# A change to a kernel

A Trainium2 kernel in raw Bass. Each change is traced through the code before it is run; then its result is given, and at the end why.

## The inputs

From the reference program:

~~~python
kernel_name = 'mk_seq_postln_d1_jaxref_r8_7f67aa'
~~~

The reference program's inputs, by name, type and shape:

~~~text
L0_attn_X: float32 [1, 1024, 256]
L0_attn_W_in: float32 [768, 256]
L0_attn_b_in: float32 [768]
L0_attn_W_out: float32 [256, 256]
L0_attn_b_out: float32 [256]
L0_ffn_gate_w: float32 [256, 8]
L0_ffn_fc1_w: float32 [8, 256, 256]
L0_ffn_fc1_b: float32 [8, 256]
L0_ffn_fc2_w: float32 [8, 256, 256]
L0_ffn_fc2_b: float32 [8, 256]
L0_ffn_alpha: float32 [8]
~~~

## The kernel

This version passes the check below. Parts that the changes do not touch are left out, as marked.

~~~python
from contextlib import ExitStack
import numpy as np
import concourse.bass as bass
from concourse import mybir
ALU = mybir.AluOpType
PE, DVE, SP = mybir.EngineType.PE, mybir.EngineType.DVE, mybir.EngineType.SP
BF16 = mybir.dt.bfloat16
I32 = mybir.dt.int32
ACT = mybir.ActivationFunctionType
AX_X = mybir.AxisListType.X
F32 = mybir.dt.float32
F32R = mybir.dt.float32r
P = 128
ROPE_THETA = 10000.0
LN_EPS = 1e-5
NORM_FLOOR = 1e-12
SLOT_TILES = 14
STEPS = 21
# ... lines 19 to 26 stand in the diff
                 columns, tables, expert_w, fc2_b, out, x1_rows, pair_rows):
    _, T, D = x_tok.shape
    S = T * P
    KD = D // P
    E = expert_w.shape[0]
# ... lines 32 to 35 left out
    TS = SLOT_TILES
    RT = ROUTED
    FIRST_ROUTED = T - RT
    assert (D, KD, NH, E, T) == (256, 2, 2, 8, 8)
    with ExitStack() as ctx:
        def sb(name, shape, dt=F32):
            return ctx.enter_context(nc.sbuf_tensor(name, shape, dt))
        def sem(name):
            return ctx.enter_context(nc.semaphore(name))
        ps = ctx.enter_context(nc.psum_tensor("ps", [P, 8, 512], F32))
# ... lines 46 to 53 left out
        ones = sb("ones", [P, P], F32R)
        rtok = sb("rtok", [P, 2, T, HALF])
        rT = sb("rT", [P, 2, S])
# ... lines 57 to 63 stand in the diff
        at = [0]
# ... lines 65 to 73 stand in the diff
        fT_hi = sb("fT_hi", [P, KD, S], F32R)
        fT_lo = sb("fT_lo", [P, KD, S], F32R)
        wkv_hi = sb("wkv_hi", [P, KD, 2 * D], F32R)
# ... lines 77 to 107 left out
        sel = sb("sel", [P, 2, T, E])
        top = sb("top", [P, 2, T])
        which = sb("which", [P, 2, T])
        gap = sb("gap", [P, T])
        th = sb("th", [P, T])
        wt = sb("wt", [P, 2, T])
        alp_of = sb("alp_of", [P, 2 * RT])
        comb0 = sb("comb0", [P, E])
        comb0T = sb("comb0T", [E, P])
# ... lines 117 to 160 stand in the diff
        y0 = sb("y0", [P, 2, D])
        g = sb("g", [P, 2, KD, P])
        w1_now = rT[:].rearrange("p a (b k d) -> p (a b) k d", b=W1_SLOTS // 2, k=KD)
        x1T = early[:, 0:KD * S].rearrange("p (t k c) -> p t k c", t=T, k=KD)
# ... lines 165 to 172 left out
        l_wq, l_wout, l_brow, l_rtok, l_rT, l_cols, l_b2, l_b2_all, l_x, l_bo = (
            sem(f"l_{n}") for n in "wq wout brow rtok rT cols b2 b2_all x bo".split())
        l_wkv = [sem(f"l_wkv{k}") for k in range(KD)]
        l_xT = [sem(f"l_xT{c}") for c in range(4)]
        l_exp, l_tab = sem("l_exp"), sem("l_tab")
        l_pair = [sem(f"l_pair{t}") for t in range(T)]
        stored, x1_stored, scattered = sem("stored"), sem("x1_stored"), sem("scattered")
        x_in = [sem(f"x_in{i}") for i in range(TS)]
        wkv_hi_ok, wkv_lo_ok, xT_hi_ok, xT_lo_ok, wq_hi_ok, wq_lo_ok = (
            sem(n) for n in "wkv_hi_ok wkv_lo_ok xT_hi_ok xT_lo_ok wq_hi_ok wq_lo_ok".split())
        kv_mm, kv_ok, rot_parts, rot_ok, vs_ok, ksq_ok, knorm_ok, kfloor_ok, krec_ok = (
            sem(n) for n in "kv_mm kv_ok rot_parts rot_ok vs_ok ksq_ok knorm_ok kfloor_ok krec_ok".split())
        q_mm, q_raw_ok, qab_ok, q_other_ok, q_rot_ok, q_sum1_ok, q_hi_ok, q_rot_lo0_ok, q_rot_lo1_ok, q_pass_lo_ok = (
            sem(n) for n in "q_mm q_raw_ok qab_ok q_other_ok q_rot_ok q_sum1_ok q_hi_ok q_rot_lo0_ok q_rot_lo1_ok q_pass_lo_ok".split())
# ... lines 187 to 196 stand in the diff
        x0T_ok, comb0_ok, comb0T_mm, comb0T_ok, d_fc1_mm, d_g_ok, d_fc2_mm, d_y_ok, d_sum_ok, pool_sum_ok = (
            sem(n) for n in "x0T_ok comb0_ok comb0T_mm comb0T_ok d_fc1_mm d_g_ok d_fc2_mm d_y_ok d_sum_ok pool_sum_ok".split())
        sum2_ok, stats2_ok, mv2_ok, sd2_ok, rstd2_ok, shift2_ok, out_ok, out_dve_ok = (
            sem(n) for n in "sum2_ok stats2_ok mv2_ok sd2_ok rstd2_ok shift2_ok out_ok out_dve_ok".split())
# ... lines 201 to 204 left out
        def tile(t):
            return slice(t * P, (t + 1) * P)
# ... lines 207 to 209 left out
        def rotary_product(t0, t1, part, c):
            tiles = slice(t0, t1)
            return (pairs((rot_a, rot_b)[part][:, tiles, :])[:, :, c, :],
                    pairs(kv[:, tiles, 0:ROT])[:, :, c if part == 0 else 1 - c, :], rtok[:, part, tiles, :])
        def rotary_sum(t0, t1, c):
            tiles = slice(t0, t1)
            return (pairs(kv[:, tiles, 0:ROT])[:, :, c, :], pairs(rot_a[:, tiles, :])[:, :, c, :],
                    pairs(rot_b[:, tiles, :])[:, :, c, :])
        EVEN, ODD = slice(0, HALF), slice(HALF, ROT)
        Q_BANK = ((4, 5), (0, 1))
# ... lines 220 to 227 stand in the diff
            _, values = nc.values_load_multi_w_load_instructions(row[0:1, s0:s1], engines=[engine], min_val=0, max_val=most,
                                                                 skip_runtime_bounds_check_because=reason)
# ... lines 230 to 236 stand in the diff
        def two(bank, i):
            return ps[:, bank[i % 2], 0:D]
        block = ctx.enter_context(nc.Block())
        @block.sync
        def _(sp):
# ... lines 242 to 260 left out
            sp.dma_start(tab[:], tables).then_inc(l_tab, 16)
            for e in range(E):
                sp.dma_start(wres[:, :, e, :], expert_w[e]).then_inc(l_exp, 16)
            for j in range(T // 2):
                if j < T // 2 - 1:
                    sp.wait_ge(x1_ok, 2 * j + 2)
                else:
                    sp.wait_ge(x1_last_ok, 2)
# ... lines 269 to 276 stand in the diff
                             expert_w[bass.ds(experts[s], 1), :, 0:KD, :].rearrange("e p k d -> p (e k) d"))\
                  .then_inc(w1_in[s % W1_SLOTS], 16)
            sp.wait_ge(scattered, 16 * TS)
            for t in range(FIRST_ROUTED, T):
# ... lines 281 to 292 left out
        def _(pool):
            g_ = nc.gpsimd
            g_.memset(raw(ones[:]), 1.0).then_inc(ones_ok, 1)
            g_.memset(ident[:], 0.0).then_inc(ident0, 1)
# ... lines 297 to 302 stand in the diff
            pool.wait_ge(l_bo, 16)
            g_.tensor_copy(bo_parts[:], bo[:]).then_inc(bo_hi_ok, 1)
            pool.wait_ge(bo_hi_ok, 1)
            g_.tensor_tensor(bo_parts[OUT_LOW:OUT_LOW + 1, :], bo[OUT_LOW:OUT_LOW + 1, :],
                            raw(bo_parts[OUT_LOW:OUT_LOW + 1, :]), ALU.subtract).then_inc(bo_ok, 1)
            pool.wait_ge(bo_ok, 1)
            pool.wait_ge(l_rtok, 16)
            for i, (t0, t1) in enumerate(POOL_ROTATES):
                pool.wait_ge(kv_ok, t1)
                for c in range(2):
                    g_.tensor_tensor(*rotary_product(t0, t1, 0, c), ALU.mult)
                    g_.tensor_tensor(*rotary_product(t0, t1, 1, c), ALU.mult).then_inc(rot_parts, 1)
# ... lines 315 to 317 left out
                g_.tensor_tensor(*rotary_sum(t0, t1, 1), ALU.add).then_inc(rot_ok, 1)
# ... lines 319 to 322 left out
            g_.tensor_tensor(qb[EVEN, 1, :], qT[ODD, half(1)], rT[ODD, 1, half(1)], ALU.mult).then_inc(q_other_ok, 1)
            pool.wait_ge(q_other_ok, 1)
            pool.wait_ge(qab_ok, 5)
            g_.tensor_tensor(qT[:, half(1)], qa[:, 1, :], qb[:, 1, :], ALU.add).then_inc(q_sum1_ok, 1)
# ... lines 327 to 337 stand in the diff
                  .then_inc(x_in[i], 16)
            def scatter(i):
                pool.wait_ge(y_ok, i + E)
                g_.indirect_dma_start(out=pair_rows[:, :],
                                      out_offset=bass.IndirectOffsetOnAxis(ap=scatter_i[:, i:i + 1], axis=0),
                                      in_=y_acc[:, i * D:(i + 1) * D], in_offset=None)\
                  .then_inc(scattered, 16)
            def dense_add(n):
                pool.wait_ge(d_y_ok, n + 1)
                if n >= 1:
# ... lines 348 to 365 stand in the diff
                scatter(i)
            for n in range(DENSE_AHEAD + 1, E + 1):
                dense_add(n)
            for t in POOL_SUMS:
                pool.wait_ge(l_pair[t], 16)
                g_.tensor_tensor(acc[:, t, :], pair(t, 0), pair(t, 1), ALU.add).then_inc(pool_sum_ok, 1)
        @block.scalar
        def _(act):
# ... lines 374 to 410 left out
            def q_raw():
                act.wait_ge(q_mm, 3)
                a.activation(qT[:, half(1)], ps[:, Q_BANK[1][0], :], ACT.Identity,
                             bias=bq[:, 0:1]).then_inc(q_raw_ok, 1)
            def q_pass(n):
                act.wait_ge(q_mm, 2 * n + 2)
                a.activation(gT_hi[:, 1, half(n)], ps[:, Q_BANK[n][1], :], ACT.Identity,
                             bias=bq[:, 1:2]).then_inc(q_hi_ok, 1)
# ... lines 419 to 432 left out
            def root(j):
                act.wait_ge(mv_ok, 2 * j + 2)
                a.activation(sd[:, 2 * j:2 * j + 2], mv[:, 2 * j:2 * j + 2, 1], ACT.Sqrt,
                             bias=eps[:]).then_inc(sd_ok, 1)
# ... lines 437 to 441 left out
            def normalise(j, src, dst, shifts, done):
                act.wait_ge(shifts, j + 1)
                for t in (2 * j, 2 * j + 1):
                    a.activation(dst[:, t, :], src[:, t, :], ACT.Identity, scale=rstd[:, t:t + 1],
                                 bias=shift[:, t:t + 1]).then_inc(done, 1)
# ... lines 447 to 454 left out
            root(3)
            x1_across(4)
# ... lines 457 to 464 stand in the diff
                    act.wait_ge(d_fc2_mm, e - 1 if e <= DENSE_AHEAD + 1 else e)
                for m in range(KD):
                    a.activation(g0[:, e % 2, m, :], two(H_BANK, e)[:, tile(m)], ACT.Gelu,
                                 bias=b1[:, e, m:m + 1]).then_inc(d_g_ok, 1)
            def dense_out(n):
# ... lines 470 to 473 left out
                a.activation(y0[:, n % 2, :], two(Y_BANK, n), ACT.Copy,
                             scale=1.0 if n == DENSE_AHEAD else comb0[:, e:e + 1]).then_inc(d_y_ok, 1)
            def gelu(s):
                act.wait_ge(fc1_mm, s + 1)
                if s >= 2:
# ... lines 479 to 490 stand in the diff
            a.copy(comb0T[:], ps[0:E, COMB_BANK, 0:P]).then_inc(comb0T_ok, 1)
# ... lines 492 to 502 stand in the diff
                    residual(s + 1)
            for e in range(DENSE_AHEAD, E):
# ... lines 505 to 507 left out
            def root2(j):
                act.wait_ge(mv2_ok, 2 * j + 2)
                a.activation(sd[:, 2 * j:2 * j + 2], mv[:, 2 * j:2 * j + 2, 1], ACT.Sqrt,
                             bias=eps[:]).then_inc(sd2_ok, 1)
            def normalise2(j):
                act.wait_ge(shift2_ok, j + 1)
                for t in (2 * j, 2 * j + 1):
                    a.activation(z[:, t, :], acc[:, t, :], ACT.Identity, scale=rstd[:, t:t + 1],
                                 bias=shift[:, t:t + 1]).then_inc(out_ok, 1)
# ... lines 517 to 524 left out
        def _(dve):
# ... lines 526 to 639 left out
            def normalise_last(src, dst, roots, recs, done):
# ... lines 641 to 643 left out
                for t in (T - 2, T - 1):
                    v.tensor_scalar(dst[:, t, :], src[:, t, :], mv[:, t, 0:1], rstd[:, t:t + 1],
                                    ALU.subtract, ALU.mult).then_inc(done, 1)
# ... lines 647 to 649 left out
            steps = [0]
            def step(ins):
                steps[0] += 1
                ins.then_inc(route, 1)
                dve.wait_ge(route, steps[0])
            def per_tile(ap):
                return ap.unsqueeze(2).to_broadcast([P, T, E])
# ... lines 657 to 667 stand in the diff
                step(v.tensor_tensor(sel[:, k, :, :], order_b, per_tile(which[:, k, :]), ALU.is_equal))
            largest(0, lg)
            step(v.scalar_tensor_tensor(out=lg2[:], in0=sel[:, 0, :, :], scalar=MASKED, in1=lg,
                                        op0=ALU.mult, op1=ALU.add))
# ... lines 672 to 788 stand in the diff
                dve.wait_ge(fc2_mm, s + 1)
                at_expert = nc.s_assert_within(s * D - offs[s], 0, (E - 1) * D,
                                               skip_runtime_bounds_check_because="a step's expert is the step less its tile")
                v.tensor_tensor(y_plus[:, s % 2, :], two(Y_BANK, s), b2_all[:, bass.ds(at_expert, D)],
                                ALU.add).then_inc(y_read, 1)
                dve.wait_ge(y_read, s + 1)
                dve.wait_ge(acc0_ok, min(s + 1, TS))
# ... lines 796 to 798 left out
                v.scalar_tensor_tensor(out=part, in0=y_plus[:, s % 2, :], scalar=w_step[:, s:s + 1], in1=part,
                                       op0=ALU.mult, op1=ALU.add).then_inc(y_ok, 1)
# ... lines 801 to 838 left out
        def _(pe):
            def product(dst, terms, opened=False):
                for k, (lh, ll, rh, rl) in enumerate(terms):
                    nc.tensor.matmul(dst, lh, rh, start=k == 0 and not opened, stop=False)
                    nc.tensor.matmul(dst, lh, rl, start=False, stop=False)
                    last = nc.tensor.matmul(dst, ll, rh, start=False, stop=k == len(terms) - 1)
# ... lines 845 to 898 left out
            def gate(t):
# ... lines 900 to 904 left out
                for k in range(KD):
                    last = nc.tensor.matmul(ps[:, LG_BANK, t * E:(t + 1) * E], x1T[:, t, k, :], gw[:, k, :],
# ... lines 907 to 943 left out
            def dense_fc1(e):
                if e >= 2:
                    pe.wait_ge(d_g_ok, 2 * e - 2)
                for m in range(KD):
                    for k in range(KD):
                        last = nc.tensor.matmul(two(H_BANK, e)[:, tile(m)], wres[:, k, e, tile(m)], x0T[:, k, :],
                                                start=k == 0, stop=k == KD - 1)
                last.then_inc(d_fc1_mm, 1)
            def dense_fc2(n):
                if n >= 2:
                    pe.wait_ge(d_y_ok, n - 1)
                if n == DENSE_AHEAD:
                    pe.wait_ge(comb0T_ok, 1)
                    nc.tensor.matmul(two(Y_BANK, n), comb0T[:], b2[:], start=True, stop=True).then_inc(d_fc2_mm, 1)
                    return
                e = dense_expert(n)
                pe.wait_ge(d_g_ok, 2 * e + 2)
                for k in range(KD):
                    last = nc.tensor.matmul(two(Y_BANK, n), g0[:, e % 2, k, :], wres[:, KD + k, e, :],
                                            start=k == 0, stop=k == KD - 1)
                last.then_inc(d_fc2_mm, 1)
            flat = chosen[:].rearrange("p t e -> p (t e)")
            def places():
                pe.wait_ge(earlier_ok, 1)
                pe.wait_ge(all_ones_ok, 2)
# ... lines 969 to 986 stand in the diff
            pe.wait_ge(z_ok, T)
            dense_fc1(0)
            dense_fc1(1)
            dense_fc2(0)
            places()
            dense_fc1(2)
            pe.wait_ge(comb0_ok, 1)
            nc.tensor.transpose(ps[0:E, COMB_BANK, 0:P], comb0[:], ident[:]).then_inc(comb0T_mm, 1)
            dense_fc2(1)
# ... lines 996 to 1013 stand in the diff
                    pe.wait_ge(xs_ok, i - 1)
                for k in range(KD):
                    last = nc.tensor.transpose(two(XS_BANK, i)[:, tile(k)], xg(i)[:, tile(k)], ident[:])
                last.then_inc(xs_mm, 1)
            def weights(blk, s):
                return wres[:, blk, :, :].rearrange("p e d -> p (e d)")[:, bass.ds(e_off[s], D)]
            def fc1(s):
                pe.wait_ge(xs_ok, min(s + 1, TS))
                pe.wait_ge(w1_in[s % W1_SLOTS], 16 * (s // W1_SLOTS + 1))
                if s >= 2:
                    pe.wait_ge(g_ok, 2 * s - 2)
# ... lines 1025 to 1029 left out
                for m in range(KD):
                    for k in range(KD):
                        last = nc.tensor.matmul(two(H_BANK, s)[:, tile(m)], w1_now[:, s % W1_SLOTS, k, tile(m)], x[:, tile(k)],
                                                start=k == 0, stop=k == KD - 1)
                last.then_inc(fc1_mm, 1)
            def fc2(s):
                pe.wait_ge(g_ok, 2 * s + 2)
                if s >= 2:
                    pe.wait_ge(y_read, s - 1)
                else:
                    pe.wait_ge(d_y_ok, DENSE_AHEAD + 1)
                for k in range(KD):
                    last = nc.tensor.matmul(two(Y_BANK, s), g[:, s % 2, k, :], weights(KD + k, s),
                                            start=k == 0, stop=k == KD - 1)
# ... lines 1044 to 1055 stand in the diff
                if s + 2 < TS:
                    x_across(s + 2)
                if s >= 1:
                    fc2(s - 1)
            pe.wait_ge(g_ok, 2 * STEPS)
            pe.wait_ge(y_read, STEPS)
# ... lines 1062 to 1064 left out
def kernel(**inputs):
# ... lines 1066 to 1069 left out
    S, D = x.shape
    T, KD, ROT = S // P, D // P, D // 2
# ... lines 1072 to 1085 left out
    E = a["ffn_gate_w"].shape[1]
    experts = np.concatenate([a["ffn_fc1_w"].reshape(E, KD, P, D), a["ffn_fc2_w"].reshape(E, KD, P, D)],
                             axis=1).transpose(0, 2, 1, 3)
    columns = np.concatenate([
        blocks(b_in[:D, None]).reshape(P, -1),
        blocks(a["ffn_gate_w"]).reshape(P, -1),
        a["ffn_fc1_b"].reshape(E, KD, P).transpose(2, 0, 1).reshape(P, -1),
# ... lines 1093 to 1111 stand in the diff
        "x_t": blocks(x.T),
        "w_kv_t": blocks(w_in[D:].T),
        "w_q_t": blocks(w_in[:D].T),
# ... lines 1115 to 1136 left out
~~~

## The check

Each version is built for the chip and then run in the instruction-level simulator with its race detector on. The run must end, and the outputs must be finite and agree with the reference within bounds. A version can fail by a data race, a semaphore race, a deadlock, NaN or inf, wrong values, a read of memory that it has not written, or a refusal by the build. The simulator fills memory that was never written with NaN and refuses most reads of bytes that still belong to an earlier tile.

## Change 1, to the kernel above

~~~diff
--- before.py
+++ after.py
@@ -19,8 +19,9 @@
 W1_SLOTS = 4
 ROUTED = 7
 DENSE_BEHIND = 1
-GATHERED_FIRST = 4
+GATHERED_FIRST = 3
 OUT_LOW = 32
+HOT_GROUPS = ((0, 8), (8, 14))
 MASKED = -3.0e38
 WARM_LOADS = 11
 def layer_kernel(nc, x_tok, x_t, w_kv_t, w_q_t, w_out_t, b_rows, b_out, rope_tok, rope_t,
@@ -57,7 +58,8 @@
         cols = sb("cols", [P, columns.shape[1]])
         bq = cols[:, 0:KD]
         gw = cols[:, KD:KD + KD * E].rearrange("p (k e) -> p k e", k=KD)
-        b1 = cols[:, KD + KD * E:KD + 2 * KD * E].rearrange("p (e k) -> p e k", k=KD)
+        b1_flat = cols[:, KD + KD * E:KD + 2 * KD * E]
+        b1 = b1_flat.rearrange("p (e k) -> p e k", k=KD)
         alp = cols[:, KD + 2 * KD * E:KD + 2 * KD * E + E]
         order = cols[:, KD + 2 * KD * E + E:KD + 2 * KD * E + 2 * E]
         tab = sb("tab", [P, tables.shape[1]])
@@ -65,9 +67,8 @@
         def table(n):
             at[0] += n
             return tab[:, at[0] - n:at[0]]
-        before_me, lane, tile_start, tile_no, choice_no = table(P), table(P), table(TS), table(2 * RT), table(2 * RT)
         base_mask = table(E * E).rearrange("p (e f) -> p e f", e=E)
-        own_lane, step_no, expert_no = table(1), table(STEPS), table(E)
+        step_end = table(STEPS * (E - 1)).rearrange("p (s e) -> p s e", s=STEPS)
         wres = sb("wres", [P, 4, E, D])
         b2 = sb("b2", [E, D])
         b2_all = sb("b2_all", [P, E * D])
@@ -117,44 +118,41 @@
         earlier = sb("earlier", [P, P], BF16)
         all_ones = sb("all_ones", [P, P], BF16)
         chosen = sb("chosen", [P, RT + 1, E], BF16)
+        chosen_sum = sb("chosen_sum", [P, E])
         base_part = sb("base_part", [P, E, E])
-        base = sb("base", [P, E])
-        place = sb("place", [P, RT, E])
+        base = sb("base", [P, E], BF16)
         place_of = sb("place_of", [P, 2 * RT, E])
         slot_i = sb("slot_i", [P, 2 * RT], I32)
         lane_i = sb("lane_i", [P, 2 * RT], I32)
-        lane_of = sb("lane_of", [P, 2 * RT])
-        tile_of = sb("tile_of", [P, 2 * RT])
-        tile_hot = sb("tile_hot", [P, 2 * RT, TS])
-        lane_hot = sb("lane_hot", [P, 2 * RT, P], BF16)
-        ids = sb("ids", [P, 2 * RT, 3], BF16)
+        lane_of = sb("lane_of", [P, 2 * RT], BF16)
+        tile_of = sb("tile_of", [P, 2 * RT], BF16)
+        step_of = sb("step_of", [P, 2 * RT], BF16)
+        lane_key = sb("lane_key", [P, P, HOT_GROUPS[0][1]], BF16)
+        tile_key = sb("tile_key", [P, TS, 2 * RT], BF16)
+        step_key = sb("step_key", [P, STEPS, 2 * RT], BF16)
+        tile_hot = sb("tile_hot", [P, TS, 2 * RT], BF16)
+        step_hot = sb("step_hot", [P, STEPS, 2 * RT], BF16)
+        lane_hot = [sb(f"lane_hot{n}", [P, P, i1 - i0], BF16) for n, (i0, i1) in enumerate(HOT_GROUPS)]
+        ids = sb("ids", [P, 2, 2 * RT], BF16)
+        tile_id = sb("tile_id", [P, 2, TS, 2 * RT], BF16)
+        alp_sel = sb("alp_sel", [P, 2 * RT, E])
         w_of = sb("w_of", [P, 2 * RT])
         w_rest = sb("w_rest", [P, 2, 2 * RT])
-        w_parts = sb("w_parts", [P, 2 * RT, 3], BF16)
-        tile_id = sb("tile_id", [P, 2 * RT, 3, TS], BF16)
-        tile_w = sb("tile_w", [P, 2 * RT, 3, TS], BF16)
+        w_parts = sb("w_parts", [P, 3, 2 * RT], BF16)
+        step_w = sb("step_w", [P, 3, STEPS, 2 * RT], BF16)
         scatter_i = sb("scatter_i", [P, TS], I32)
-        slot_lane = sb("slot_lane", [P, TS])
         gather_i = sb("gather_i", [P, TS], I32)
+        choice_i = sb("choice_i", [P, TS], I32)
         first = sb("first", [P, TS])
-        w_slot = sb("w_slot", [P, 2, TS])
-        start_i = sb("start_i", [P, E], I32)
-        start_s = sb("start_s", [P, E], I32)
-        start = sb("start", [P, E])
         passed = sb("passed", [P, STEPS, E - 1])
         eps_s = sb("eps_s", [P, STEPS])
         w_off = sb("w_off", [P, STEPS], I32)
         e_no = sb("e_no", [P, STEPS], I32)
-        tau_s = sb("tau_s", [P, STEPS])
+        b_off = sb("b_off", [P, STEPS], I32)
         y_off = sb("y_off", [P, STEPS], I32)
-        pos_s = sb("pos_s", [P, STEPS])
-        own_e = sb("own_e", [P, STEPS])
-        mask_s = sb("mask_s", [P, STEPS])
-        tau_hot = sb("tau_hot", [P, STEPS, TS])
+        step_at = sb("step_at", [P, STEPS])
+        w_high_mid = sb("w_high_mid", [P, STEPS])
         w_step = sb("w_step", [P, STEPS])
-        eps_hot = sb("eps_hot", [P, STEPS, E])
-        b1_part = sb("b1_part", [P, STEPS, KD, E])
-        b1_step = sb("b1_step", [P, STEPS, KD])
         y_plus = sb("y_plus", [P, 2, D])
         x0T = sb("x0T", [P, KD, P])
         g0 = sb("g0", [P, 2, KD, P])
@@ -187,10 +185,10 @@
         a_mm, acol_ok, wo_hi_ok, wo_lo_ok = (sem(n) for n in "a_mm acol_ok wo_hi_ok wo_lo_ok".split())
         o_mm, ones_ok, bo_hi_ok, bo_ok, z_ok, stats_ok, mv_ok, sd_ok, rstd_ok, shift_ok, x1_ok, x1_last_ok, x1T_mm, x1T_ok, x1T_odd_ok = (
             sem(n) for n in "o_mm ones_ok bo_hi_ok bo_ok z_ok stats_ok mv_ok sd_ok rstd_ok shift_ok x1_ok x1_last_ok x1T_mm x1T_ok x1T_odd_ok".split())
-        ident0, ident_ok, const_ok, all_ones_ok, earlier_ok, ids_ok = (
-            sem(n) for n in "ident0 ident_ok const_ok all_ones_ok earlier_ok ids_ok".split())
-        lg_mm, route, gap_ok, th_ok, chosen_ok, pos_mm, tile_id_ok, hot_ok, inv_mm, idx_ok, scatter_ok, tile_w_ok, w_mm, first_ok, plan, w_off_ok, y_off_ok, w_side, b1_ok, w_step_ok, e_no_ok = (
-            sem(n) for n in "lg_mm route gap_ok th_ok chosen_ok pos_mm tile_id_ok hot_ok inv_mm idx_ok scatter_ok tile_w_ok w_mm first_ok plan w_off_ok y_off_ok w_side b1_ok w_step_ok e_no_ok".split())
+        ident0, ident_ok, const_ok, all_ones_ok, earlier_ok = (
+            sem(n) for n in "ident0 ident_ok const_ok all_ones_ok earlier_ok".split())
+        lg_mm, route, gap_ok, th_ok, wt_ok, alp_sel_ok, alp_of_ok, chosen_ok, base_ok, pos_mm, keys_ok, tile_id_ok, hot_ok, inv_mm, idx_ok, scatter_ok, w_parts_ok, step_w_ok, w_mm, first_ok, w_off_ok, y_off_ok, w_side, b_off_ok, w_step_ok, e_no_ok = (
+            sem(n) for n in "lg_mm route gap_ok th_ok wt_ok alp_sel_ok alp_of_ok chosen_ok base_ok pos_mm keys_ok tile_id_ok hot_ok inv_mm idx_ok scatter_ok w_parts_ok step_w_ok w_mm first_ok w_off_ok y_off_ok w_side b_off_ok w_step_ok e_no_ok".split())
         xs_mm, xs_ok, fc1_mm, g_ok, fc2_mm, acc0_ok, y_read, y_ok = (
             sem(n) for n in "xs_mm xs_ok fc1_mm g_ok fc2_mm acc0_ok y_read y_ok".split())
         w1_in = [sem(f"w1_in{i}") for i in range(W1_SLOTS)]
@@ -220,8 +218,8 @@
         X1T_BANK = (2, 3, 0, 2, 3, 0, 2, 3)
         LG_BANK, POS_BANK, INV_BANK = 1, 4, 1
         COMB_BANK = 2
-        INV_AT, W_AT = 128, 128
-        W_BANK = POS_BANK
+        INV_AT, W_AT = 128, 256
+        W_BANK = INV_BANK
         def x1T_before(t):
             return (t + 1) // 2, t // 2
         def loaded(engine, row, most, reason, s0=0, s1=STEPS):
@@ -230,7 +228,6 @@
             return list(values)
         XS_BANK, H_BANK, Y_BANK = (0, 2), (3, 6), (5, 7)
         POOL_SUMS = (2, 4, 6)
-        HOT_GROUPS = ((0, 4), (4, 8), (8, 12), (12, 14))
         DENSE_AHEAD = E - DENSE_BEHIND
         def dense_expert(n):
             return n if n < DENSE_AHEAD else n - 1
@@ -269,8 +266,10 @@
                 sp.dma_start(x1_rows.rearrange("(p t) d -> p t d", t=T)[:, 2 * j:2 * j + 2, :],
                              x1[:, 2 * j:2 * j + 2, :]).then_inc(x1_stored, 16)
             sp.wait_ge(e_no_ok, 1)
-            experts = loaded(SP, e_no, E - 1, "counts of E - 1 comparisons")
+            experts = loaded(SP, e_no, E - 1, "counts of E - 1 comparisons", 0, W1_SLOTS)
             for s in range(STEPS):
+                if s == W1_SLOTS:
+                    experts += loaded(SP, e_no, E - 1, "counts of E - 1 comparisons", W1_SLOTS, STEPS)
                 if s >= W1_SLOTS:
                     sp.wait_ge(fc1_mm, s - W1_SLOTS + 1)
                 sp.dma_start(w1_now[:, s % W1_SLOTS, :, :],
@@ -297,6 +296,21 @@
             g_.memset(eps[:], LN_EPS).then_inc(const_ok, 1)
             g_.memset(all_ones[:], 1.0).then_inc(all_ones_ok, 1)
             g_.memset(chosen[:, RT, :], 0.0).then_inc(all_ones_ok, 1)
+            g_.iota(lane_key[:], pattern=[[1, P], [0, HOT_GROUPS[0][1]]], base=0, channel_multiplier=0,
+                    allow_small_or_imprecise_dtypes=True).then_inc(keys_ok, 1)
+            g_.iota(tile_key[:], pattern=[[P, TS], [0, 2 * RT]], base=0, channel_multiplier=0,
+                    allow_small_or_imprecise_dtypes=True).then_inc(keys_ok, 1)
+            g_.iota(step_key[:], pattern=[[1, STEPS], [0, 2 * RT]], base=-E, channel_multiplier=0,
+                    allow_small_or_imprecise_dtypes=True).then_inc(keys_ok, 1)
+            g_.iota(ids[:, 0, :], pattern=[[0, 2 * RT]], base=0, channel_multiplier=2 * T,
+                    allow_small_or_imprecise_dtypes=True).then_inc(keys_ok, 1)
+            g_.iota(ids[:, 1, :].rearrange("p (k t) -> p k t", k=2), pattern=[[1, 2], [2, RT]], base=2 * FIRST_ROUTED,
+                    channel_multiplier=0, allow_small_or_imprecise_dtypes=True).then_inc(keys_ok, 1)
+            g_.iota(step_at[:], pattern=[[D, STEPS]], base=0, channel_multiplier=0,
+                    allow_small_or_imprecise_dtypes=True).then_inc(keys_ok, 1)
+            pool.wait_ge(all_ones_ok, 1)
+            g_.affine_select(out=earlier[:], in_=all_ones[:], compare_op=ALU.is_gt, fill=0.0, base=0,
+                            pattern=[[1, P]], channel_multiplier=-1).then_inc(earlier_ok, 1)
             pool.wait_ge(ident0, 1)
             g_.affine_select(out=ident[:], in_=ident[:], compare_op=ALU.not_equal, fill=1.0, base=0,
                             pattern=[[-1, P]], channel_multiplier=1).then_inc(ident_ok, 1)
@@ -327,11 +341,6 @@
             pool.wait_ge(q_hi_ok, 4)
             g_.tensor_tensor(gT_lo[:, 0, half(1)], qT[:, half(1)], raw(gT_hi[:, 0, half(1)]),
                             ALU.subtract).then_inc(q_rot_lo1_ok, 1)
-            pool.wait_ge(l_tab, 16)
-            g_.tensor_copy(earlier[:], before_me).then_inc(earlier_ok, 1)
-            g_.tensor_copy(ids[:, :, 0], own_lane.to_broadcast([P, 2 * RT])).then_inc(ids_ok, 1)
-            g_.tensor_copy(ids[:, :, 1], tile_no).then_inc(ids_ok, 1)
-            g_.tensor_copy(ids[:, :, 2], choice_no).then_inc(ids_ok, 1)
             def gather(i):
                 g_.indirect_dma_start(out=xg(i), out_offset=None, in_=x1_rows[:, :],
                                       in_offset=bass.IndirectOffsetOnAxis(ap=gather_i[:, i:i + 1], axis=0))\
@@ -348,18 +357,39 @@
                     pool.wait_ge(d_sum_ok, n)
                 g_.tensor_tensor(acc[:, 0, :], x1[:, 0, :] if n == 0 else acc[:, 0, :], y0[:, n % 2, :],
                                  ALU.add).then_inc(d_sum_ok, 1)
+            sides = [0]
+            def w_side_of(ins):
+                sides[0] += 1
+                ins.then_inc(w_side, 1)
+                pool.wait_ge(w_side, sides[0])
+            routed = slice(FIRST_ROUTED, T)
+            pool.wait_ge(l_cols, 16)
+            pool.wait_ge(chosen_ok, 1)
+            g_.tensor_tensor(alp_sel[:].rearrange("p (k t) e -> p k t e", k=2), sel[:, :, routed, :],
+                             alp.unsqueeze(1).unsqueeze(1).to_broadcast([P, 2, RT, E]), ALU.mult).then_inc(alp_sel_ok, 1)
+            pool.wait_ge(wt_ok, 1)
+            pool.wait_ge(alp_of_ok, 1)
+            w_side_of(g_.tensor_tensor(w_of[:].rearrange("p (k t) -> p k t", k=2), wt[:, :, routed],
+                                       alp_of[:].rearrange("p (k t) -> p k t", k=2), ALU.mult))
+            w_side_of(g_.tensor_copy(w_parts[:, 0, :], w_of[:]))
+            w_side_of(g_.tensor_tensor(w_rest[:, 0, :], w_of[:], w_parts[:, 0, :], ALU.subtract))
+            w_side_of(g_.tensor_copy(w_parts[:, 1, :], w_rest[:, 0, :]))
+            w_side_of(g_.tensor_tensor(w_rest[:, 1, :], w_rest[:, 0, :], w_parts[:, 1, :], ALU.subtract))
+            g_.tensor_copy(w_parts[:, 2, :], w_rest[:, 1, :]).then_inc(w_parts_ok, 1)
             pool.wait_ge(x1_ok, 1)
-            for n in range(4):
-                dense_add(n)
-            pool.wait_ge(ids_ok, 3)
+            dense_add(0)
+            dense_add(1)
             pool.wait_ge(x1_stored, 16 * (T // 2))
             pool.wait_ge(idx_ok, 1)
             for i in range(GATHERED_FIRST):
                 gather(i)
-            for n in range(4, DENSE_AHEAD + 1):
-                dense_add(n)
+                if i >= 1:
+                    dense_add(i + 1)
             for i in range(GATHERED_FIRST, TS):
-                pool.wait_ge(xs_ok, i - GATHERED_FIRST + 2)
+                if i <= DENSE_AHEAD:
+                    dense_add(i)
+                if i >= GATHERED_FIRST + 2:
+                    pool.wait_ge(xs_ok, i - GATHERED_FIRST)
                 gather(i)
             pool.wait_ge(scatter_ok, 1)
             for i in range(TS):
@@ -457,8 +487,6 @@
             a.copy(x0T[:], x1T[:, 0, :, :]).then_inc(x0T_ok, 1)
             x1_across(6)
             a.activation(table_unused[:, 0:1], eps[:], ACT.Gelu)
-            act.wait_ge(gap_ok, 1)
-            a.activation(th[:], gap[:], ACT.Tanh, scale=0.5).then_inc(th_ok, 1)
             def dense_gelu(e):
                 act.wait_ge(d_fc1_mm, e + 1)
                 if e >= 2:
@@ -479,12 +507,14 @@
                     act.wait_ge(fc2_mm, s - 1)
                 for m in range(KD):
                     a.activation(g[:, s % 2, m, :], two(H_BANK, s)[:, tile(m)], ACT.Gelu,
-                                 bias=b1_step[:, s, m:m + 1]).then_inc(g_ok, 1)
+                                 bias=b1_flat[:, m:m + KD * (E - 1) + 1][:, bass.ds(b1_at[s], 1)]).then_inc(g_ok, 1)
             def residual(i):
                 act.wait_ge(x_in[i], 16)
                 a.activation(y_acc[:, i * D:(i + 1) * D], xg(i), ACT.Copy, scale=first[:, i:i + 1]).then_inc(acc0_ok, 1)
             dense_gelu(0)
             dense_gelu(1)
+            act.wait_ge(gap_ok, 1)
+            a.activation(th[:], gap[:], ACT.Tanh, scale=0.5).then_inc(th_ok, 1)
             act.wait_ge(comb0_ok, 1)
             dense_out(0)
             act.wait_ge(comb0T_mm, 1)
@@ -492,11 +522,12 @@
             for e in range(2, DENSE_AHEAD):
                 dense_gelu(e)
                 dense_out(e - 1)
+            act.wait_ge(b_off_ok, 1)
+            b1_at = loaded(mybir.EngineType.Activation, b_off, KD * (E - 1), "counts of E - 1 comparisons")
             dense_out(DENSE_AHEAD - 1)
             dense_out(DENSE_AHEAD)
             act.wait_ge(first_ok, 1)
             residual(0)
-            act.wait_ge(b1_ok, 1)
             for s in range(STEPS):
                 gelu(s)
                 if s + 1 < TS:
@@ -657,11 +688,13 @@
             routed = slice(FIRST_ROUTED, T)
             order_b = order.unsqueeze(1).to_broadcast([P, T, E])
             lg = ps[:, LG_BANK, 0:T * E].rearrange("p (t e) -> p t e", t=T)
-            pos = ps[:, POS_BANK, 0:RT * E].rearrange("p (t e) -> p t e", t=RT)
-            count = ps[:, POS_BANK, RT * E:(RT + 1) * E]
+            place = ps[:, POS_BANK, 0:RT * E]
+            begins = ps[:, POS_BANK, RT * E + 1:(RT + 1) * E]
             dve.wait_ge(lg_mm, T)
             def largest(k, src):
                 step(v.reduce_max(top[:, k, :], src, axis=AX_X))
+                if k == 1:
+                    v.tensor_tensor(gap[:], top[:, 0, :], top[:, 1, :], ALU.subtract).then_inc(gap_ok, 1)
                 step(v.tensor_tensor(hit[:], src, per_tile(top[:, k, :]), ALU.is_equal))
                 step(v.tensor_tensor(hit[:], hit[:], order_b, ALU.mult))
                 step(v.reduce_max(which[:, k, :], hit[:], axis=AX_X))
@@ -672,117 +705,71 @@
             largest(1, lg2[:])
             dve.wait_ge(all_ones_ok, 2)
             v.tensor_tensor(chosen[:, 0:RT, :], sel[:, 0, routed, :], sel[:, 1, routed, :], ALU.add).then_inc(chosen_ok, 1)
-            v.tensor_tensor(gap[:], top[:, 0, :], top[:, 1, :], ALU.subtract).then_inc(gap_ok, 1)
+            step(v.tensor_reduce(chosen_sum[:], sel[:, :, routed, :].rearrange("p k t e -> p e k t"),
+                                 axis=mybir.AxisListType.XY, op=ALU.add))
+            dve.wait_ge(l_tab, 16)
+            step(v.tensor_tensor(base_part[:], chosen_sum[:].unsqueeze(1).to_broadcast([P, E, E]), base_mask, ALU.mult))
+            v.reduce_sum(base[:], base_part[:], axis=AX_X).then_inc(base_ok, 1)
             dve.wait_ge(th_ok, 1)
             v.tensor_scalar(wt[:, 0, :], th[:], 0.5, 0.5, ALU.mult, ALU.add)
-            step(v.tensor_scalar(wt[:, 1, :], th[:], -0.5, 0.5, ALU.mult, ALU.add))
+            v.tensor_scalar(wt[:, 1, :], th[:], -0.5, 0.5, ALU.mult, ALU.add).then_inc(wt_ok, 1)
+            dve.wait_ge(wt_ok, 1)
             step(v.tensor_scalar(comb0[:], sel[:, 0, 0, :], wt[:, 0, 0:1], None, ALU.mult))
             step(v.scalar_tensor_tensor(out=comb0[:], in0=sel[:, 1, 0, :], scalar=wt[:, 1, 0:1], in1=comb0[:],
                                         op0=ALU.mult, op1=ALU.add))
             v.tensor_tensor(comb0[:], comb0[:], alp, ALU.mult).then_inc(comb0_ok, 1)
-            dve.wait_ge(l_tab, 16)
+            dve.wait_ge(alp_sel_ok, 1)
+            v.reduce_sum(alp_of[:], alp_sel[:], axis=AX_X).then_inc(alp_of_ok, 1)
             dve.wait_ge(pos_mm, 1)
-            step(v.tensor_tensor(base_part[:], count.unsqueeze(1).to_broadcast([P, E, E]), base_mask, ALU.mult))
-            step(v.reduce_sum(base[:], base_part[:], axis=AX_X))
-            step(v.tensor_tensor(place[:], pos, base[:].unsqueeze(1).to_broadcast([P, RT, E]), ALU.add))
             step(v.tensor_tensor(place_of[:].rearrange("p (k t) e -> p k (t e)", k=2),
                                  sel[:, :, routed, :].rearrange("p k t e -> p k (t e)"),
-                                 place[:].rearrange("p t e -> p (t e)").unsqueeze(1).to_broadcast([P, 2, RT * E]),
-                                 ALU.mult))
-            step(v.reduce_sum(lane_of[:], place_of[:], axis=AX_X))
-            step(v.tensor_copy(slot_i[:], lane_of[:]))
+                                 place.unsqueeze(1).to_broadcast([P, 2, RT * E]), ALU.mult))
+            step(v.reduce_sum(slot_i[:], place_of[:], axis=AX_X))
             step(v.tensor_scalar(lane_i[:], slot_i[:], P - 1, None, ALU.bitwise_and))
             v.tensor_copy(lane_of[:], lane_i[:])
             step(v.tensor_tensor(tile_of[:], slot_i[:], lane_i[:], ALU.subtract))
-            wide = [P, 2 * RT, TS]
-            step(v.tensor_tensor(tile_hot[:], tile_start.unsqueeze(1).to_broadcast(wide),
-                                 tile_of[:].unsqueeze(2).to_broadcast(wide), ALU.is_equal))
-            dve.wait_ge(ids_ok, 3)
-            for i0, i1 in HOT_GROUPS:
+            dve.wait_ge(keys_ok, 6)
+            step(v.tensor_tensor(tile_hot[:], tile_key[:], tile_of[:].unsqueeze(1).to_broadcast([P, TS, 2 * RT]), ALU.is_equal))
+            v.tensor_tensor(tile_id[:], tile_hot[:].unsqueeze(1).to_broadcast([P, 2, TS, 2 * RT]),
+                            ids[:].unsqueeze(2).to_broadcast([P, 2, TS, 2 * RT]), ALU.mult).then_inc(tile_id_ok, 1)
+            for hot, (i0, i1) in zip(lane_hot, HOT_GROUPS):
                 n = i1 - i0
-                v.tensor_tensor(tile_id[:, i0:i1, :, :], tile_hot[:, i0:i1, :].unsqueeze(2).to_broadcast([P, n, 3, TS]),
-                                ids[:, i0:i1, :].unsqueeze(3).to_broadcast([P, n, 3, TS]), ALU.mult).then_inc(tile_id_ok, 1)
-                v.tensor_tensor(lane_hot[:, i0:i1, :], lane.unsqueeze(1).to_broadcast([P, n, P]),
-                                lane_of[:, i0:i1].unsqueeze(2).to_broadcast([P, n, P]),
+                v.tensor_tensor(hot[:], lane_key[:, :, 0:n], lane_of[:, i0:i1].unsqueeze(1).to_broadcast([P, P, n]),
                                 ALU.is_equal).then_inc(hot_ok, 1)
-            step(v.tensor_tensor(place_of[:].rearrange("p (k t) e -> p k t e", k=2), sel[:, :, routed, :],
-                                 alp.unsqueeze(1).unsqueeze(1).to_broadcast([P, 2, RT, E]), ALU.mult))
-            v.reduce_sum(alp_of[:], place_of[:], axis=AX_X).then_inc(w_side, 1)
+            step(v.scalar_tensor_tensor(out=step_of[:].rearrange("p (k t) -> p k t", k=2),
+                                        in0=tile_of[:].rearrange("p (k t) -> p k t", k=2), scalar=1.0 / P,
+                                        in1=which[:, :, routed], op0=ALU.mult, op1=ALU.subtract))
+            step(v.tensor_tensor(step_hot[:], step_key[:], step_of[:].unsqueeze(1).to_broadcast([P, STEPS, 2 * RT]), ALU.is_equal))
             dve.wait_ge(inv_mm, 1)
-            lane_ps, tile_ps, choice_ps = (ps[:, INV_BANK, INV_AT + c * TS:INV_AT + (c + 1) * TS] for c in range(3))
-            v.tensor_scalar(slot_lane[:], lane_ps, float(T), None, ALU.mult).then_inc(route, 1)
-            steps[0] += 1
-            dve.wait_ge(route, steps[0])
-            v.tensor_tensor(gather_i[:], slot_lane[:], tile_ps, ALU.add).then_inc(idx_ok, 1)
-            planned = [0]
-            def plan_step(ins):
-                planned[0] += 1
-                ins.then_inc(plan, 1)
-                dve.wait_ge(plan, planned[0])
-            def by_expert(ap):
-                return ap.unsqueeze(2).to_broadcast([P, STEPS, E - 1])
-            plan_step(v.tensor_scalar(start_i[:], base[:], float(TS * P - 1), None, ALU.min))
-            plan_step(v.tensor_scalar(start_s[:], start_i[:], 7, None, ALU.logical_shift_right))
-            plan_step(v.tensor_copy(start[:], start_s[:]))
-            plan_step(v.tensor_tensor(start[:], start[:], expert_no, ALU.add))
-            plan_step(v.tensor_tensor(passed[:], by_expert(step_no),
-                                      start[:, 1:E].unsqueeze(1).to_broadcast([P, STEPS, E - 1]), ALU.is_ge))
-            plan_step(v.reduce_sum(eps_s[:], passed[:], axis=AX_X))
+            row_ps, tile_ps = (ps[:, INV_BANK, INV_AT + c * TS:INV_AT + (c + 1) * TS] for c in range(2))
+            v.tensor_tensor(scatter_i[:], row_ps, tile_ps, ALU.add).then_inc(scatter_ok, 1)
+            dve.wait_ge(scatter_ok, 1)
+            v.tensor_scalar(gather_i[:], scatter_i[:], 1, None, ALU.logical_shift_right).then_inc(idx_ok, 1)
+            dve.wait_ge(w_parts_ok, 1)
+            v.tensor_tensor(step_w[:], step_hot[:].unsqueeze(1).to_broadcast([P, 3, STEPS, 2 * RT]),
+                            w_parts[:].unsqueeze(2).to_broadcast([P, 3, STEPS, 2 * RT]), ALU.mult).then_inc(step_w_ok, 1)
+            step(v.tensor_tensor(passed[:], step_end, begins.unsqueeze(1).to_broadcast([P, STEPS, E - 1]), ALU.is_gt))
+            step(v.reduce_sum(eps_s[:], passed[:], axis=AX_X))
             v.tensor_copy(e_no[:], eps_s[:]).then_inc(e_no_ok, 1)
             v.tensor_scalar(w_off[:], eps_s[:], float(D), None, ALU.mult).then_inc(w_off_ok, 1)
-            plan_step(v.tensor_tensor(tau_s[:], step_no, eps_s[:], ALU.subtract))
-            v.tensor_scalar(y_off[:], tau_s[:], float(D), None, ALU.mult).then_inc(y_off_ok, 1)
-            v.tensor_scalar(first[:], choice_ps, -1.0, 1.0, ALU.mult, ALU.add).then_inc(first_ok, 1)
-            dve.wait_ge(idx_ok, 1)
-            v.scalar_tensor_tensor(out=scatter_i[:], in0=gather_i[:], scalar=2.0, in1=choice_ps,
-                                   op0=ALU.mult, op1=ALU.add).then_inc(scatter_ok, 1)
-            sides = [1]
-            def w_step_of(ins):
-                sides[0] += 1
-                ins.then_inc(w_side, 1)
-                dve.wait_ge(w_side, sides[0])
-            dve.wait_ge(w_side, 1)
-            w_step_of(v.tensor_tensor(w_of[:].rearrange("p (k t) -> p k t", k=2), wt[:, :, routed],
-                                      alp_of[:].rearrange("p (k t) -> p k t", k=2), ALU.mult))
-            w_step_of(v.tensor_copy(w_parts[:, :, 0], w_of[:]))
-            w_step_of(v.tensor_tensor(w_rest[:, 0, :], w_of[:], w_parts[:, :, 0], ALU.subtract))
-            w_step_of(v.tensor_copy(w_parts[:, :, 1], w_rest[:, 0, :]))
-            w_step_of(v.tensor_tensor(w_rest[:, 1, :], w_rest[:, 0, :], w_parts[:, :, 1], ALU.subtract))
-            w_step_of(v.tensor_copy(w_parts[:, :, 2], w_rest[:, 1, :]))
-            v.tensor_tensor(tile_w[:], tile_hot[:].unsqueeze(2).to_broadcast([P, 2 * RT, 3, TS]),
-                            w_parts[:].unsqueeze(3).to_broadcast([P, 2 * RT, 3, TS]), ALU.mult).then_inc(tile_w_ok, 1)
+            v.tensor_scalar(b_off[:], eps_s[:], float(KD), None, ALU.mult).then_inc(b_off_ok, 1)
+            v.scalar_tensor_tensor(out=y_off[:], in0=eps_s[:], scalar=float(-D), in1=step_at[:],
+                                   op0=ALU.mult, op1=ALU.add).then_inc(y_off_ok, 1)
+            step(v.tensor_scalar(choice_i[:], scatter_i[:], 1, None, ALU.bitwise_and))
+            v.tensor_scalar(first[:], choice_i[:], -1.0, 1.0, ALU.mult, ALU.add).then_inc(first_ok, 1)
             def x_evict(i):
                 dve.wait_ge(xs_mm, i + 1)
                 v.tensor_copy(xs[:, i * D:(i + 1) * D], two(XS_BANK, i)).then_inc(xs_ok, 1)
-            x_evict(0)
-            plan_step(v.tensor_tensor(eps_hot[:], eps_s[:].unsqueeze(2).to_broadcast([P, STEPS, E]),
-                                      expert_no.unsqueeze(1).to_broadcast([P, STEPS, E]), ALU.is_equal))
-            plan_step(v.tensor_tensor(b1_part[:], eps_hot[:].unsqueeze(2).to_broadcast([P, STEPS, KD, E]),
-                                      b1.rearrange("p e k -> p k e").unsqueeze(1).to_broadcast([P, STEPS, KD, E]),
-                                      ALU.mult))
-            v.reduce_sum(b1_step[:], b1_part[:], axis=AX_X).then_inc(b1_ok, 1)
-            x_evict(1)
-            dve.wait_ge(w_mm, 1)
-            w_high, w_mid, w_low = (ps[:, W_BANK, W_AT + c * TS:W_AT + (c + 1) * TS] for c in range(3))
-            plan_step(v.tensor_copy(w_slot[:, 0, :], w_high))
-            plan_step(v.tensor_tensor(w_slot[:, 1, :], w_slot[:, 0, :], w_mid, ALU.add))
-            plan_step(v.tensor_tensor(w_slot[:, 0, :], w_slot[:, 1, :], w_low, ALU.add))
-            plan_step(v.scalar_tensor_tensor(out=pos_s[:], in0=tau_s[:], scalar=float(P), in1=own_lane.to_broadcast([P, STEPS]),
-                                             op0=ALU.mult, op1=ALU.add))
-            plan_step(v.tensor_tensor(passed[:], by_expert(pos_s[:]),
-                                      base[:, 1:E].unsqueeze(1).to_broadcast([P, STEPS, E - 1]), ALU.is_ge))
-            plan_step(v.reduce_sum(own_e[:], passed[:], axis=AX_X))
-            plan_step(v.tensor_tensor(mask_s[:], own_e[:], eps_s[:], ALU.is_equal))
-            plan_step(v.scalar_tensor_tensor(out=tau_hot[:], in0=tile_start.unsqueeze(1).to_broadcast([P, STEPS, TS]),
-                                             scalar=1.0 / P, in1=tau_s[:].unsqueeze(2).to_broadcast([P, STEPS, TS]),
-                                             op0=ALU.mult, op1=ALU.is_equal))
-            plan_step(v.tensor_tensor(tau_hot[:], tau_hot[:], w_slot[:, 0, :].unsqueeze(1).to_broadcast([P, STEPS, TS]),
-                                      ALU.mult))
-            plan_step(v.reduce_sum(w_step[:], tau_hot[:], axis=AX_X))
-            v.tensor_tensor(w_step[:], w_step[:], mask_s[:], ALU.mult).then_inc(w_step_ok, 1)
-            x_evict(2)
             dve.wait_ge(y_off_ok, 1)
             offs = loaded(DVE, y_off, (TS - 1) * D, "step less counts of experts begun, capped at the last tile")
+            dve.wait_ge(w_mm, 1)
+            w_high, w_mid, w_low = (ps[:, W_BANK, W_AT + c * STEPS:W_AT + (c + 1) * STEPS] for c in range(3))
+            step(v.tensor_copy(w_high_mid[:], w_high))
+            step(v.tensor_tensor(w_high_mid[:], w_high_mid[:], w_mid, ALU.add))
+            v.tensor_tensor(w_step[:], w_high_mid[:], w_low, ALU.add).then_inc(w_step_ok, 1)
+            x_evict(0)
+            x_evict(1)
+            x_evict(2)
             dve.wait_ge(w_step_ok, 1)
             dve.wait_ge(l_b2_all, 16)
             def y_add(s):
@@ -969,18 +956,30 @@
                 pe.wait_ge(z_ok, T)
                 pe.wait_ge(chosen_ok, 1)
                 nc.tensor.matmul(ps[:, POS_BANK, 0:(RT + 1) * E], earlier[:], flat, start=True, stop=False)
-                for back in range(1, RT + 1):
-                    last = nc.tensor.matmul(ps[:, POS_BANK, back * E:(RT + 1) * E], all_ones[:], flat[:, 0:(RT + 1 - back) * E],
-                                            start=False, stop=back == RT)
-                last.then_inc(pos_mm, 1)
+                for back in range(1, RT):
+                    nc.tensor.matmul(ps[:, POS_BANK, back * E:RT * E], all_ones[:], flat[:, 0:(RT - back) * E],
+                                     start=False, stop=False)
+                pe.wait_ge(base_ok, 1)
+                nc.tensor.matmul(ps[:, POS_BANK, 0:(RT + 1) * E].rearrange("p (t e) -> p t e", e=E), all_ones[:],
+                                 base[:].unsqueeze(1).to_broadcast([P, RT + 1, E]), start=False, stop=True).then_inc(pos_mm, 1)
+            def pair_lane(i):
+                group = 0 if i < HOT_GROUPS[0][1] else 1
+                return lane_hot[group][:, :, i - HOT_GROUPS[group][0]]
             def inverted(group):
-                pe.wait_ge(tile_id_ok, group + 1)
+                pe.wait_ge(tile_id_ok, 1)
                 pe.wait_ge(hot_ok, group + 1)
                 for i in range(*HOT_GROUPS[group]):
-                    last = nc.tensor.matmul(ps[:, INV_BANK, INV_AT:INV_AT + 3 * TS], lane_hot[:, i, :],
-                                            tile_id[:, i, :, :].rearrange("p a j -> p (a j)"),
+                    last = nc.tensor.matmul(ps[:, INV_BANK, INV_AT:INV_AT + 2 * TS], pair_lane(i),
+                                            tile_id[:, :, :, i].rearrange("p c j -> p (c j)"),
                                             start=i == 0, stop=i == 2 * RT - 1)
                 return last
+            def step_weights():
+                pe.wait_ge(step_w_ok, 1)
+                for i in range(2 * RT):
+                    last = nc.tensor.matmul(ps[:, W_BANK, W_AT:W_AT + 3 * STEPS], pair_lane(i),
+                                            step_w[:, :, :, i].rearrange("p c s -> p (c s)"),
+                                            start=i == 0, stop=i == 2 * RT - 1)
+                last.then_inc(w_mm, 1)
             pe.wait_ge(l_exp, 16 * E)
             pe.wait_ge(l_b2, 16)
             pe.wait_ge(x0T_ok, 1)
@@ -996,18 +995,18 @@
             dense_fc1(3)
             dense_fc2(2)
             inverted(0)
-            inverted(1)
+            inverted(1).then_inc(inv_mm, 1)
             dense_fc1(4)
-            inverted(2)
-            inverted(3).then_inc(inv_mm, 1)
             dense_fc2(3)
-            for e in range(5, DENSE_AHEAD):
-                dense_fc1(e)
-                dense_fc2(e - 1)
-            dense_fc2(DENSE_AHEAD - 1)
-            dense_fc2(DENSE_AHEAD)
+            step_weights()
+            dense_fc1(5)
+            dense_fc2(4)
             pe.wait_ge(w_off_ok, 1)
             e_off = loaded(PE, w_off, (E - 1) * D, "counts of E - 1 comparisons")
+            dense_fc1(6)
+            dense_fc2(5)
+            dense_fc2(6)
+            dense_fc2(DENSE_AHEAD)
             def x_across(i):
                 pe.wait_ge(x_in[i], 16)
                 if i >= 2:
@@ -1044,12 +1043,6 @@
                 last.then_inc(fc2_mm, 1)
             x_across(0)
             x_across(1)
-            pe.wait_ge(tile_w_ok, 1)
-            for i in range(2 * RT):
-                last = nc.tensor.matmul(ps[:, W_BANK, W_AT:W_AT + 3 * TS], lane_hot[:, i, :],
-                                        tile_w[:, i, :, :].rearrange("p a j -> p (a j)"),
-                                        start=i == 0, stop=i == 2 * RT - 1)
-            last.then_inc(w_mm, 1)
             for s in range(STEPS + 1):
                 if s < STEPS:
                     fc1(s)
@@ -1093,19 +1086,13 @@
         np.broadcast_to(a["ffn_alpha"], (P, E)),
         np.broadcast_to(np.arange(E, 0, -1, dtype=np.float32), (P, E)),
     ], axis=1)
-    lanes, tiles = np.arange(P, dtype=np.float32), np.arange(T, dtype=np.float32)
+    steps, later = np.arange(STEPS, dtype=np.float32), np.arange(1, E, dtype=np.float32)
+    on = steps[:, None] - later[None, :] + 1
     def everywhere(row):
         return np.broadcast_to(np.asarray(row, dtype=np.float32).reshape(-1), (P, np.size(row)))
     tables = np.concatenate([
-        (lanes[:, None] < lanes[None, :]).astype(np.float32),
-        everywhere(lanes),
-        everywhere(np.arange(SLOT_TILES) * P),
-        everywhere(np.tile(tiles[T - ROUTED:], 2)),
-        everywhere(np.repeat(np.arange(2), ROUTED)),
         everywhere(np.arange(E)[None, :] < np.arange(E)[:, None]),
-        lanes[:, None],
-        everywhere(np.arange(STEPS)),
-        everywhere(np.arange(E)),
+        everywhere(np.where(on >= SLOT_TILES, 2 * S + 1, P * on)),
     ], axis=1)
     arrays = {
         "x_tok": x.reshape(T, P, D).transpose(1, 0, 2),
~~~

### Trace

1. Hunks in the diff's order.
 - Constants: `GATHERED_FIRST` 4 to 3, `HOT_GROUPS` becomes two groups.
 - `cols`/`tab` views: `b1_flat` and `step_end` are added; lane, tile and step tables go.
 - Buffers: `base`, `lane_of`, `tile_of`, `step_of`, the keys, hots and `ids` are BF16; `lane_hot` becomes a list; `choice_i`, `b_off`, `step_at` and `w_high_mid` are new.
 - Semaphores: `keys_ok`, `base_ok`, `wt_ok`, `alp_sel_ok`, `alp_of_ok`, `w_parts_ok`, `step_w_ok` and `b_off_ok` are new; `plan`, `ids_ok`, `tile_w_ok` and `b1_ok` go.
 - Banks: `W_BANK` moves to bank 1 at column 256.
 - SP: expert registers are loaded in two parts.
 - Pool: iotas and `earlier`; the weight splits move here; gathers and `dense_add` are interleaved anew.
 - ACT: tanh moves, and the expert bias is read through `b1_at`.
 - DVE: routing and plan are rewritten.
 - PE: `places`, `inverted` and `step_weights`, and their places in the dense sequence.
 - Host: tables shrink to `base_mask` and `step_end`.

2. Numbers held in BF16. `lane_of` is at most 127. `tile_of` is 128 times at most 13. `ids[:, 0, :]` is 16p, at most 2032 = 127 x 16. `ids[:, 1, :]` is 2 + k + 2t, at most 15. Each fits 8 significant bits. The sum is 2(8p + tile) + k, so a shift right by 1 gives the row of the `"(p t) d"` view. `which` is 8 - e, hence `step_of` = tile + e - 8, and `step_key` is s - 8. These agree.

3. Does the base product give slot starts? `base_part` sums earlier experts' counts per partition, at most 14 per row. The all-ones matmul adds them over partitions. The `earlier` matmul with `start=True` writes all 64 columns, so every bit is set before `start=False` matmuls add. Column block RT of `chosen` is the zero memset, so `begins` holds pure starts. For s = 0 and expert 1, `on` is 0 and the entry is 0; 0 > begins is false, so expert 0 is used. The arithmetic closes. `reduce_sum` writes a BF16 output; whether an allowance for that stands in lines 46 to 53 is not printed, so it decides nothing here.

4. Bank 1 is shared by logits, inverse and weights. `inverted` waits `hot_ok`, posted after DVE's logit work. `step_weights` waits `step_w_ok`, posted after DVE has waited `scatter_ok`, so the read of columns 128 to 155 is over. The weight group's `start=True` clears bits of a finished group only. Columns 256 to 318 fit the bank. Closed.

5. Operand legality: `v.tensor_tensor(scatter_i[:], row_ps, tile_ps, ALU.add)`. Both inputs are slices of `ps[:, INV_BANK, ...]`. The Trainium skill's PSUM page states that a VectorE instruction may take at most one PSUM tensor input, and that the second is read as zeros with no error. On silicon `scatter_i` would be 16p alone, naming a row of tile 0 for every slot. The weight path avoids this with `v.tensor_copy(w_high_mid[:], w_high)` first. This is a fault; as the page describes it, it corrupts values on a chip.

6. Does the new semaphore chain close into a cycle? PE's `places` waits `base_ok`, which DVE posts before waiting `th_ok`. ACT posts `th_ok` after gelus 0 and 1, whose fc1 products PE issues first. Pool's `w_parts_ok` needs `wt_ok` and `alp_of_ok`, both ahead of DVE's wait on it. `idx_ok` needs `inv_mm`, issued before `dense_fc1(4)`. PE's `w_off_ok` wait follows `step_weights`, and DVE needs only `step_w`'s inputs to get there. No cycle appears.

7. Pool's dense additions, by hand. First `dense_add(0)` and `dense_add(1)` run. In the first gather loop i = 0 adds nothing, i = 1 calls `dense_add(2)`, i = 2 calls `dense_add(3)`. The second loop is `range(3, 14)` with `if i <= DENSE_AHEAD: dense_add(i)`; DENSE_AHEAD is 7. So i = 3 calls `dense_add(3)` again, then 4, 5, 6, 7. The tail loop `range(DENSE_AHEAD + 1, E + 1)` calls 8. That makes ten calls against nine dense outputs. Does some guard skip the repeat? `dense_add` has none: it waits, and always issues the add.

8. The two calls with n = 3. Both wait `d_y_ok >= 4` and `d_sum_ok >= 3`. Additions 0, 1 and 2 supply the count of 3. The first call's add raises the count to 4 only on completion. The second call's wait is already met at 3, so it does not cover that completion. Between them stands only `gather`-free control: `gather(2)` comes before the first call. The second add reads and writes `acc[:, 0, :]`, which the first writes, with no wait on the first. The Trainium skill's GPSIMD page gives the Q7 cores' partition shares: consecutive Pool instructions on the same partitions stay with one core, while its completion count gates only whoever waits. The kernel itself puts a `d_sum_ok` wait between every pair of such adds, which the repeat defeats.

9. A second pair does not depend on same-engine order. `dense_add(3)` reads `y0[:, 1, :]`. ACT's `dense_out(5)` writes `y0[:, 1, :]`. Its guard is among lines 470 to 473 left out; the only signal of consumption is `d_sum_ok`, which reaches 4 with the first n = 3 add. A guard sized for one add per output lets ACT overwrite `y0[:, 1, :]` while the repeated add may still read it. After the repeat every count is one ahead: `dense_add(4)` waits 4, met before the repeat's add completes, and the later releases of `y0` come one add early.

10. Numerically the repeat adds output 3 twice into `acc[:, 0, :]`, or output 5 in its place. Tile 0 would then be wrong even if no race were reported.

11. Remaining places. SP loads four experts, then 17 more at s = 4: 21 in all. The bias view spans KD(E - 1) + 1 = 15 columns from m, and `b_off` is at most 14, so it stays inside. Gathers from i = 5 wait `xs_ok` at i - 3; PE and DVE supply that from earlier gathers. `lane_hot[1]` has six columns and indices 8 to 13 map to 0 to 5.

12. Ranking. The duplicated `dense_add(3)` is in the printed loop bounds and happens on every run; its accesses to `acc[:, 0, :]` and `y0[:, 1, :]` lack a covering count, and a race detector meets that during the run. Wrong values from it would show only when outputs are compared. A refusal over the BF16 reduction or the PSUM pair stays possible but is not shown by the printed lines. The forecast is a data race.

Verdict before the run: it fails with a data race (chance of passing: 6 in 100).

### Result

The version was refused by the build.

~~~text
ValueError: Not accumulating in float32! This might be a precision bug. Fix or silence `with nc.allow_low_precision(reason=...):`
  line 1121, in kernel: layer_kernel(nc, *args, out.ap(), *scratch)
  line 555, in layer_kernel: @block.vector
  line 712, in _: v.reduce_sum(base[:], base_part[:], axis=AX_X).then_inc(base_ok, 1)
~~~

## Trying a fix

The refusal names line 712, `v.reduce_sum(base[:], base_part[:], axis=AX_X)`. The change made `base` BF16, so the reduction accumulates into a non-float32 output. Step 3 left this open. The numbers are small: a partition contributes at most 14 choices, so the finished sum survives a cast; only the accumulator is at fault. `reduce_sum(slot_i[:], ...)` is the same slip, because the change sends that sum straight to I32. A repair can reduce into F32 and convert afterwards, keeping BF16 `base` for the matmul. `chosen_sum` is free once `base_part` is made, and `eps_s` until the plan, so neither needs a new buffer. The build stopped before two faults of steps 5 and 7: two PSUM inputs in the `scatter_i` add, and `dense_add(3)` issued twice. Both are mended too.

~~~diff
--- before.py
+++ after.py
@@ -387,5 +387,5 @@
                     dense_add(i + 1)
             for i in range(GATHERED_FIRST, TS):
-                if i <= DENSE_AHEAD:
+                if GATHERED_FIRST < i <= DENSE_AHEAD:
                     dense_add(i)
                 if i >= GATHERED_FIRST + 2:
@@ -710,5 +710,6 @@
             dve.wait_ge(l_tab, 16)
             step(v.tensor_tensor(base_part[:], chosen_sum[:].unsqueeze(1).to_broadcast([P, E, E]), base_mask, ALU.mult))
-            v.reduce_sum(base[:], base_part[:], axis=AX_X).then_inc(base_ok, 1)
+            step(v.reduce_sum(chosen_sum[:], base_part[:], axis=AX_X))
+            v.tensor_copy(base[:], chosen_sum[:]).then_inc(base_ok, 1)
             dve.wait_ge(th_ok, 1)
             v.tensor_scalar(wt[:, 0, :], th[:], 0.5, 0.5, ALU.mult, ALU.add)
@@ -725,5 +726,6 @@
                                  sel[:, :, routed, :].rearrange("p k t e -> p k (t e)"),
                                  place.unsqueeze(1).to_broadcast([P, 2, RT * E]), ALU.mult))
-            step(v.reduce_sum(slot_i[:], place_of[:], axis=AX_X))
+            step(v.reduce_sum(eps_s[:, 0:2 * RT], place_of[:], axis=AX_X))
+            step(v.tensor_copy(slot_i[:], eps_s[:, 0:2 * RT]))
             step(v.tensor_scalar(lane_i[:], slot_i[:], P - 1, None, ALU.bitwise_and))
             v.tensor_copy(lane_of[:], lane_i[:])
@@ -743,5 +745,6 @@
             dve.wait_ge(inv_mm, 1)
             row_ps, tile_ps = (ps[:, INV_BANK, INV_AT + c * TS:INV_AT + (c + 1) * TS] for c in range(2))
-            v.tensor_tensor(scatter_i[:], row_ps, tile_ps, ALU.add).then_inc(scatter_ok, 1)
+            step(v.tensor_copy(first[:], row_ps))
+            v.tensor_tensor(scatter_i[:], first[:], tile_ps, ALU.add).then_inc(scatter_ok, 1)
             dve.wait_ge(scatter_ok, 1)
             v.tensor_scalar(gather_i[:], scatter_i[:], 1, None, ALU.logical_shift_right).then_inc(idx_ok, 1)
~~~

Both reductions now end in F32, and every intermediate result is waited for through `step` before it is read. The scratch columns are rewritten only after those waits, and no space is added. The nine dense additions run once each, 0 to 8. `scatter_i` has one PSUM input. The remaining risk is a fault that the build refusal hid: the earlier gathers may reuse bytes still in use, since the layout behind `xg` is not printed, or a left-out guard may disagree with the new order. Chance of passing: 72 in 100.

The patched version passed the check.

The run confirms that the four hunks together build and pass; the patched version was not run on a chip. It cures the refusal: both sums end in float32 and are converted afterwards. It gives up the direct reductions into `base` and `slot_i`, at the price of three more copies, each with one more `step` wait. The mends to `slot_i`, `scatter_i` and `dense_add` were not tested alone, so none is proven necessary for the check. That the `slot_i` sum is the same slip is therefore likely, not shown. The try's words "only the accumulator is at fault" say too much. Every partial sum for `base` is a whole number of at most 14, which BF16 holds exactly, so the values of `base` are the same with either accumulator. For this sum the patch satisfies the build's precision guard and mends no wrong number.

## Why change 1 failed

The rule comes from the message: a summing reduction that does not accumulate in float32, here one with a BF16 output, is refused unless an allowance is in force. Whether an I32 output is refused too was not run. The build raises it while tracing the vector block, so nothing was simulated. Before the change, `base` was float32 by default, and the slot sum went into float32 `lane_of` before `tensor_copy` made it I32.

On a chip. The build refuses this version, so no program exists and nothing reaches a chip.

The trace in hindsight. Step 3 went wrong. It saw that "`reduce_sum` writes a BF16 output", then set the matter aside on the chance of an allowance in unprinted lines, and step 12 ranked a race above it. The build comes before any race detector. The printed diff showed the new dtype on `base`, no `with` around the call, and a kernel before it whose changed reductions went to float32 tiles. No step visited the `slot_i` reduction.

The count in step 7 holds: ten calls for nine outputs, with `dense_add(3)` twice. The patched version issues each once. Whether the detector would have reported the repeat was not run.

Step 5's two PSUM inputs, `row_ps` and `tile_ps`, break a rule of the Trainium skill's PSUM page. The patched version copies `row_ps` into `first` before the add. The failing run reached neither.

To carry over. When a change narrows the dtype of a tile, or redirects a reduction to a narrower or integer tile, list every summing reduction that writes it, such as `reduce_sum` or `tensor_reduce` with `ALU.add`, and look for an `allow_low_precision` in force at each. Settle that build check before ranking any fault that needs a run.
